# A change to a kernel

A Trainium2 kernel in raw Bass. Each change is traced through the code before it is run; then its result is given, and at the end why.

## The inputs

From the reference program:

~~~python
kernel_name = 'mk_decoder_postln_d4_seqx_r4_11e1e7'
~~~

The reference program's inputs, by name, type and shape:

~~~text
x: float32 [2, 1024, 256]
ctx_1024: float32 [2, 77, 256]
mask_S2_ik0: int32 [77]
mask_BxS2_bf0: bool [2, 77]
mask_Bx1xSxS2_ik1: int32 [2, 1, 1024, 77]
L0_attn_w_i: float32 [256]
L0_attn_w_f: float32 [256]
L0_attn_w_h: float32 [256]
L0_xattn_qkv_w: float32 [768, 256]
L0_xattn_proj_w: float32 [256, 256]
L0_xattn_proj_b: float32 [256]
L0_ffn_W_exp: float32 [256, 1024]
L0_ffn_b_exp: float32 [1024]
L0_ffn_up_weights: float32 [10, 512, 2, 2]
L0_ffn_up_bias: float32 [1024]
L0_ffn_down_weights: float32 [10, 512, 2, 2]
L0_ffn_W_con: float32 [1024, 256]
L0_ffn_b_con: float32 [256]
L0_ffn_down_bias: float32 [256]
L1_attn_Wq: float32 [256, 256]
L1_attn_bq: float32 [256]
L1_attn_Wk: float32 [256, 256]
L1_attn_bk: float32 [256]
L1_attn_Wv: float32 [256, 256]
L1_attn_bv: float32 [256]
L1_attn_Wo: float32 [256, 256]
L1_attn_bo: float32 [256]
L1_xattn_Wq: float32 [256, 256]
L1_xattn_Wk: float32 [256, 256]
L1_xattn_Wv: float32 [256, 256]
L1_xattn_Wo: float32 [256, 256]
L1_ffn_Wr: float32 [256, 8]
L1_ffn_Wg: float32 [8, 256, 512]
L1_ffn_Wu: float32 [8, 256, 512]
L1_ffn_Wd: float32 [8, 512, 256]
L1_ffn_Sg: float32 [256, 512]
L1_ffn_Su: float32 [256, 512]
L1_ffn_Sd: float32 [512, 256]
L2_attn_Wq: float32 [16, 16]
L2_attn_Wk: float32 [16, 16]
L2_attn_Wv: float32 [16, 16]
L2_attn_W_out: float32 [256, 256]
L2_attn_b_out: float32 [256]
L2_xattn_Wq: float32 [256, 64]
L2_xattn_bq: float32 [64]
L2_xattn_Wk: float32 [256, 64]
L2_xattn_bk: float32 [64]
L2_ffn_gate_W: float32 [256, 8]
L2_ffn_W1: float32 [8, 256, 128]
L2_ffn_b1: float32 [8, 128]
L2_ffn_W2: float32 [8, 128, 256]
L2_ffn_b2: float32 [8, 256]
L2_ffn_Ws1: float32 [256, 128]
L2_ffn_bs1: float32 [128]
L2_ffn_Ws2: float32 [128, 256]
L2_ffn_bs2: float32 [256]
L2_ffn_route_scale: float32 []
L3_attn_Wq: float32 [256, 256]
L3_attn_Wk: float32 [256, 256]
L3_attn_Wv: float32 [256, 256]
L3_attn_Wo: float32 [256, 256]
L3_xattn_Wq: float32 [256, 256]
L3_xattn_Wk: float32 [256, 256]
L3_xattn_Wv: float32 [256, 256]
L3_xattn_Wo: float32 [256, 256]
L3_ffn_router_w: float32 [256, 16]
L3_ffn_router_b: float32 [16]
L3_ffn_w1: float32 [16, 256, 512]
L3_ffn_b1: float32 [16, 512]
L3_ffn_w2: float32 [16, 512, 256]
L3_ffn_b2: float32 [16, 256]
~~~

## The kernel

This version passes the check below. Parts that the changes do not touch are left out, as marked.

~~~python
from contextlib import ExitStack
import concourse.bass as bass
from concourse import mybir
F32 = mybir.dt.float32
F32R = mybir.dt.float32r
BF16 = mybir.dt.bfloat16
I32 = mybir.dt.int32
U8 = mybir.dt.uint8
U32 = mybir.dt.uint32
ALU = mybir.AluOpType
ACT = mybir.ActivationFunctionType
AX = mybir.AxisListType
P = 128
D = 256
KT = D // P
NB = 2
S = 1024
T = NB * S
NT = T // P
CH = 512
NCH = T // CH
M = 77
H = 16
HD = D // H
HU = 4
# ... lines 26 to 37 left out
def named(**items):
    return type("Named", (), items)
def sems(nc, names):
    return named(**{n: nc.alloc_semaphore(f"{n}_{tag()}") for n in names.split()})
def sbuf(nc, st, name, shape, dt=F32):
    return st.enter_context(nc.sbuf_tensor(f"{name}_{tag()}", shape, dt))
def psum(nc, st, name, shape, dt=F32):
    return st.enter_context(nc.psum_tensor(f"{name}_{tag()}", shape, dt))
def over(ap, n):
    return ap.unsqueeze(1).broadcast_to([ap.shape[0], n, ap.shape[1]])
def last(ap, n):
    return ap.unsqueeze(2).broadcast_to([ap.shape[0], ap.shape[1], n])
def setup(nc, env, dram):
    with ExitStack() as st:
# ... lines 52 to 70 left out
        def _(pool):
# ... lines 72 to 100 left out
            pool.affine_select(out=env.window_qk[:, :], in_=env.window_qk[:, :], compare_op=ALU.is_ge, fill=MASKED,
# ... lines 102 to 113 stand in the diff
        stat = sbuf(nc, st, "stat", [P, 2, 6])
# ... lines 115 to 118 left out
        make = None
# ... lines 120 to 129 stand in the diff
                make(pool)
        def tokens(t):
            return rows(t) if rows else slice(t * P, (t + 1) * P)
# ... lines 133 to 135 left out
        def _(pe):
            def turn(t):
                pe.wait_ge(s.normed, t + 1)
                if t >= TRING:
                    pe.wait_ge(s.stored, t - TRING + 1)
# ... lines 141 to 146 stand in the diff
                mm = products(pe, t, y_ps[:, t % RING, 0:D], kept)
                if not kept:
                    for k in range(KT):
                        mm = pe.matmul(y_ps[:, t % RING, k * P:(k + 1) * P], env.xT[:, k, tokens(t)], env.ident[:, :],
                                       start=False, stop=True, skip_group_check=True)
# ... lines 152 to 159 stand in the diff
                dve.wait_ge(s.y_ready, t + 1)
                if kept:
                    if t >= RING:
                        dve.wait_ge(s.normed, t - RING + 1)
# ... lines 164 to 174 left out
            for t in range(NT):
# ... lines 176 to 183 left out
                if t >= 2:
                    dve.wait_ge(s.measured, t - 1)
                dve.bn_stats(stat[:, t % 2, :], summed_rows(t)).then_inc(s.stated, 1)
                if closing:
                    offset(t // 2 - 1)
# ... lines 189 to 194 stand in the diff
                act.wait_ge(s.spun, t + 1)
                act.activation(env.xT[:, :, tokens(t)], tr_ps[:, t % TRING, 0:D].rearrange("p (k n) -> p k n", k=KT), ACT.Copy)\
                   .then_inc(s.stored, 1)
# ... lines 198 to 210 left out
def turned(env, y):
    def products(pe, t, out, kept):
        for k in range(KT):
            mm = pe.matmul(out[:, k * P:(k + 1) * P], y(k, t), env.ident[:, :], start=(k == 0), stop=kept,
                           skip_group_check=True)
        return mm
    return products
# ... lines 218 to 220 left out
def folding(nc, env, st, dram, fold):
    SUB = 32
# ... lines 223 to 231 left out
    rows = sbuf(nc, st, "rows", [P, NB8, D + 1])
    mixed = sbuf(nc, st, "mixed", [P, NB8, D + 1])
    ups = sbuf(nc, st, "ups", [P, 3, NB8])
    A = psum(nc, st, "A", [P, NB8, D])
    B = psum(nc, st, "B", [P, NB8, D])
# ... lines 237 to 468 left out
def wide_cross(nc, env, dram, fold):
    scale = float(32 ** -0.5)
    NK = NB * M
    HT = NT // NB
# ... lines 473 to 483 left out
        sc = sbuf(nc, st, "sc", [P, HT, M])
# ... lines 485 to 604 left out
        row_norm(nc, env, proj, rows=rows, kept=False)
def butterfly_ffn(nc, env, dram, fold, ahead):
    NF = FF // P
# ... lines 608 to 716 left out
def stacked_attention(nc, env, dram, kind, scale, w_count, ahead=None):
    TL = S // P
    HALVES = S // CH
    TH = TL // HALVES
    RING = 3
    SLOTS = 3
    PROBS = 3
    LAG = 2
# ... lines 725 to 735 left out
    biased = "bv" in dram
# ... lines 737 to 766 left out
    for item in splits[0:8]:
# ... lines 768 to 773 left out
        for item in projections_due(c):
# ... lines 775 to 952 left out
                def group(step, p, c):
                    pack = steps[step % nS] if step is not None else []
                    chunk = chunks[c % nC] if c is not None else []
                    if pack:
                        g = step // nS
                        if step:
                            pe.wait_ge(s.exp_done, 2 * (step - 1) + p + 1)
                        if p == 0 and opens[step % nS]:
                            pe.wait_ge(c_loaded[half_of[step % nS]], 32 * (g + 1))
                    if chunk:
                        gm = c // nC
                        if p == 0 and c % nC == 0:
                            pe.wait_ge(*stacks_done(gm))
                            if gm == 0:
                                pe.wait_ge(s.opened, 16 * 2 * HU)
                                pe.wait_ge(s.opened_low, 16 * HU)
                        t, k0, k1, _ = chunk[0]
                        masked = kind == "causal" and k1 == (t + 1) * P
                    for side in range(2 if pack else 0):
                        j, lo, hi, _ = pack[0]
                        rows = slice(64 * side, 64 * (side + 1))
                        mm = pe.matmul(st_ps[:, p, side, 0:hi - lo], kst[rows, g % SLOTS, p, j * P:(j + 1) * P], qst[rows, g % SLOTS, p, lo:hi],
                                       start=True, stop=True, skip_group_check=True)
                        if side:
                            mm.then_inc(s.s_ready, 1)
                    for side in range(2 if chunk else 0):
                        key = ("piece", c, 2 * (1 - p) + side)
                        room(key)
                        rows = slice(64 * side, 64 * side + HP)
                        mm = pe.matmul(spot(key)[:, 0:k1 - k0], qst[rows, gm % SLOTS, 1 - p, t * P:(t + 1) * P],
                                       kst[rows, gm % SLOTS, 1 - p, k0:k1], start=True, stop=(not masked), skip_group_check=True)
                        if not masked:
                            mm.then_inc(s.dve_filled, 1)
                    for side in range(2 if chunk and masked else 0):
                        to = spot(("piece", c, 2 * (1 - p) + side))
                        pe.matmul(to[:, k1 - k0 - P:k1 - k0], env.identb[:, :], env.causal_qk[:, :], start=False, stop=True,
                                  skip_group_check=True).then_inc(s.dve_filled, 1)
# ... lines 990 to 1136 left out
                def turned(step):
                    hc = step // nS * HALVES + half_of[step % nS]
                    dve.wait_ge(s.av_done, step + 1)
                    if hc:
                        dve.wait_ge(s.divided, hc)
                    dve.transpose(byq[:, :], acc[:, :]).then_inc(s.turned, 1)
                    dve.wait_ge(s.turned, hc + 1)
                    dve.reciprocal(inv[:, :], byq[:, :].rearrange("p (n r) -> p n r", r=2 * HD)[:, :, HD]).then_inc(s.inverted, 1)
# ... lines 1145 to 1174 left out
        row_norm(nc, env, project, ahead=ahead)
def self_attention(nc, env, dram, kind, scale, weights, w_count, ahead=None, masks=None):
    TL = S // P
    HALVES = S // CH
    TH = TL // HALVES
    RING = 3
    SLOTS = 3
    PROBS = 3
    LAG = 2
# ... lines 1184 to 1190 left out
    biased = "bv" in dram
# ... lines 1192 to 1219 left out
        for what in ("keys", "queries"):
# ... lines 1221 to 1227 left out
        for item in projections_due(c):
# ... lines 1229 to 1242 left out
    with ExitStack() as st:
# ... lines 1244 to 1523 left out
                def turned(step):
                    hc = step // nS * HALVES + half_of[step % nS]
                    dve.wait_ge(s.av_done, step + 1)
                    if hc:
                        dve.wait_ge(s.divided, hc)
                    dve.transpose(byq[:, :], acc[:, :]).then_inc(s.turned, 1)
                    dve.wait_ge(s.turned, hc + 1)
                    dve.reciprocal(inv[:, :], byq[:, :].rearrange("p (n r) -> p n r", r=2 * HD)[:, :, HD]).then_inc(s.inverted, 1)
# ... lines 1532 to 1555 left out
        def project(pe, t, out, kept):
            for g in range(KT):
# ... lines 1558 to 1564 stand in the diff
    TL = S // P
# ... lines 1566 to 1568 left out
    HALVES = S // CH
# ... lines 1570 to 1582 left out
    with ExitStack() as st:
# ... lines 1584 to 1825 left out
        if G == 1:
            def project(pe, t, out, kept):
# ... lines 1828 to 1836 stand in the diff
    CT = 1024
    HV = CT // CH
    peel = NG - 2 * ((NG - 2) // 2)
    biased = "b1" in dram
    NW = 2 if glu else 1
    NWE = NW * KT * per * F + NF * D
    R = 2 if glu else 4
    with ExitStack() as st:
        y = sbuf(nc, st, "y", [P, KT, T])
        y_bias = sbuf(nc, st, "y_bias", [P, KT])
        with ExitStack() as inner:
            x_hi = sbuf(nc, inner, "x_hi", [P, KT, T], F32R)
# ... lines 1849 to 1856 stand in the diff
            before = sbuf(nc, inner, "before", [P, E, E])
            rank = sbuf(nc, inner, "rank", [P, NT, E])
            above = sbuf(nc, inner, "above", [P, NT, E])
            total = sbuf(nc, inner, "total", [P, NT])
# ... lines 1861 to 1866 left out
# ... lines 1867 to 1881 stand in the diff
# ... lines 1882 to 1884 left out
            def down_w(w, slot, f, m):
                at = NW * KT * per * F + f * D + m * P
                return w[:, slot, at:at + P]
            def bank(slot, half, f, ring):
                return ((slot * HV + half) * NF + f) % ring
            def turns(eng, first, turn):
                for i in range(peel):
                    turn(first + i, i, (first + i) % 2, (first + i) // 2 + 1)
                if NG > peel:
                    with eng.Fori(0, (NG - peel) // 2) as i:
                        for j in range(2):
                            k = i * 2 + (first + peel + j)
# ... lines 1897 to 1905 stand in the diff
                    sp.dma_start(b2[:, :], dram["b2"]).then_inc(s.loaded, 16)
                if "bs2" in dram:
                    sp.dma_start(y_bias[:, :], dram["bs2"]).then_inc(s.loaded, 16)
                opened = [False]
                for c in range(T // CT):
                    def turn(k, e, slot, uses):
                        sp.wait_ge(s.w_split, k + 1)
                        for a, n in enumerate(("W1", "Wu")[:NW]):
                            to = raw[:, slot, a * KT * per * F:(a + 1) * KT * per * F].rearrange("p (k f) -> p k f", k=KT)
                            sp.dma_start(to, dram[n][e].rearrange("(k p) f -> p k f", p=P)).then_inc(w_ready[slot], 16)
                        to = raw[:, slot, NW * KT * per * F:].rearrange("p (f n) -> p f n", n=D)
# ... lines 1917 to 1951 left out
# ... lines 1952 to 1962 stand in the diff
                mm.then_inc(s.turned, 1)
                pe.wait_ge(s.x_lo_ready, KT)
                pe.wait_ge(s.kept, 1)
                for c in range(T // CT):
# ... lines 1967 to 1977 left out
                    def down(k, slot, half, opens, closes):
                        pe.wait_ge(s.mul_done, (k * HV + half) * NF + (NF + 4))
                        for m in range(KT):
                            for f in range(NF):
                                for i, (w, h) in enumerate(((w_hi, hid_hi), (w_hi, hid_lo), (w_lo, hid_hi))):
                                    mm = pe.matmul(y_ps[:, half, m, :], down_w(w, slot, f, m), h[:, half, f, :],
                                                   start=(opens and f == 0 and i == 0), stop=(closes and f == NF - 1 and i == 2),
                                                   skip_group_check=True)
# ... lines 1986 to 2032 left out
            def _(dve):
                done = [0]
                def link(ins):
                    done[0] += 1
# ... lines 2037 to 2047 stand in the diff
                for k in range(KT):
                    dve.wait_ge(s.x_hi_ready, k + 1)
                    dve.tensor_tensor(x_lo[:, k, :], env.xT[:, k, :], x_hi[:, k, :].bitcast(F32), ALU.subtract).then_inc(s.x_lo_ready, 1)
                dve.wait_ge(s.acted, 1)
# ... lines 2052 to 2096 left out
def routed_moe(nc, env, dram, E, K, F, glu, shared, out=None, ahead=None):
    NF = F // P
    NW = 2 if glu else 1
    TB = P
    NBLK = (T * K + E * (TB - 1)) // TB
    TK = T * K
    KB = K.bit_length() - 1
    NWE = NW * KT * F + NF * D
    biased = not glu
    ROW = NWE + (NF if biased else 0)
    WB = 4 if glu else 6
    XB = 8
    AHEAD = 6
# ... lines 2110 to 2120 stand in the diff
        top = sbuf(nc, st, "top", [P, NT, 8])
        topi = sbuf(nc, st, "topi", [P, NT, 8], U32)
        total = sbuf(nc, st, "total", [P, NT])
        g = sbuf(nc, st, "g", [P, NT, K])
        idf = sbuf(nc, st, "idf", [P, NT, K])
        eq = sbuf(nc, st, "eq", [P, NT, K, E])
        prod = sbuf(nc, st, "prod", [P, NT, K, E])
# ... lines 2128 to 2132 left out
        end = sbuf(nc, st, "end", [P, E])
        begin = sbuf(nc, st, "begin", [P, E])
        slot_f = sbuf(nc, st, "slot_f", [P, NT, K])
        slot = sbuf(nc, st, "slot", [P, NT, K], I32)
        lane_i = sbuf(nc, st, "lane_i", [P, NT, K], I32)
# ... lines 2138 to 2150 stand in the diff
        blk = sbuf(nc, st, "blk", [1, NBLK])
        owner_f = sbuf(nc, st, "owner_f", [1, NBLK])
        owner = sbuf(nc, st, "owner", [1, NBLK], I32)
        dense = sbuf(nc, st, "dense", [P, NT, E])
        gT = sbuf(nc, st, "gT", [E, T])
# ... lines 2156 to 2159 left out
        hid = sbuf(nc, st, "hid", [P, 2, NF, CH if shared else TB])
        yb = sbuf(nc, st, "yb", [P, 4, D])
        room = sbuf(nc, st, "room", [P, RG * GT * K * D])
# ... lines 2163 to 2165 left out
        rstd = sbuf(nc, st, "rstd", [P, NT])
# ... lines 2167 to 2178 stand in the diff
                     "mixed measured rooted normed spun kept out_stored")
        w_ready = (s.w0, s.w1, s.w2, s.w3, s.w4, s.w5)
        x_ready = (s.x0, s.x1, s.x2, s.x3, s.x4, s.x5, s.x6, s.x7)
        stored = (s.stored0, s.stored1, s.stored2, s.stored3)
        got = (s.got0, s.got1, s.got2, s.got3)
        rows, ys = env.rows_dram, env.ys_dram
# ... lines 2185 to 2189 left out
        def down_w(src_w, f):
            at = NW * KT * F + f * D
# ... lines 2192 to 2200 stand in the diff
            sp.dma_start(rows.rearrange("(t p) d -> p t d", p=P), env.x[:, :, :]).then_inc(s.rows_stored, 16)
            sp.wait_ge(s.owner_ready, 1)
# ... lines 2203 to 2225 left out
        def _(pool):
            def iota(out, pattern, base, step):
                pool.iota(out, pattern, base=base, channel_multiplier=step, allow_small_or_imprecise_dtypes=True).then_inc(s.filled, 1)
            iota(e_id[:, :], [[1, E]], 0, 0)
# ... lines 2230 to 2239 stand in the diff
                    pool.wait_ge(s.t_ready, j - XB + 1)
                pool.indirect_dma_start(out=xb[:, j % XB, :], out_offset=None, in_=rows[:, :],
                                        in_offset=bass.IndirectOffsetOnAxis(ap=src[:, j:j + 1], axis=0)).then_inc(x_ready[j % XB], 16)
            pool.wait_ge(s.rows_stored, 16)
# ... lines 2244 to 2246 left out
            for j in range(NBLK):
                if j + AHEAD < NBLK:
                    fetch(j + AHEAD)
                pool.wait_ge(s.y_kept, j + 1)
                pool.indirect_dma_start(out=yk, out_offset=bass.IndirectOffsetOnAxis(ap=dst[:, j:j + 1], axis=0),
# ... lines 2252 to 2263 stand in the diff
                    if n >= 2:
# ... lines 2265 to 2270 left out
            def shared_down(c):
# ... lines 2272 to 2281 stand in the diff
                pe.wait_ge(s.shared_loaded, 16)
                shared_up(0)
            pe.wait_ge(s.sel_ready, 1)
            flat = sel[:, :, :].rearrange("p e t -> p (e t)")
            pe.matmul(C[:, 0, 0:TE], env.ones[:, :], flat, start=True, stop=True)
# ... lines 2287 to 2313 stand in the diff
                    pe.wait_ge(s.t_kept, j - 1)
# ... lines 2315 to 2317 left out
            def lift(j):
# ... lines 2319 to 2326 left out
                for a in range(NW):
                    for f in range(NF):
                        for k in range(KT):
                            mm = pe.matmul(A[:, j % 2 * 2 + a, f * TB:(f + 1) * TB], up_w(w[:, j % WB], a, k, f), xbT[:, j % 2, k, :],
                                           start=(k == 0), stop=(k == KT - 1), skip_group_check=True)
# ... lines 2332 to 2343 stand in the diff
            for j in range(NBLK):
                if j + 1 < NBLK:
                    spin(j + 1)
# ... lines 2347 to 2352 stand in the diff
                pe.wait_ge(s.normed, t + 1)
                if t >= 2:
                    pe.wait_ge(s.kept, t - 1)
                for k in range(KT):
                    mm = pe.transpose(B[:, t % 2, k * P:(k + 1) * P], env.x[:, t, k * P:(k + 1) * P], env.ident[:, :])
                mm.then_inc(s.spun, 1)
        @block.scalar
# ... lines 2360 to 2368 stand in the diff
                    act_e.activation(act[:, c % 2, f, :], A[:, n % 2 * 2, :], ACT.Silu).then_inc(s.s_act, 1)
            def turn(j):
                act_e.wait_ge(s.t_ready, j + 1)
# ... lines 2372 to 2405 left out
        def _(dve):
            done = [0]
            def link(ins):
                done[0] += 1
                ins.then_inc(s.chain, 1)
                dve.wait_ge(s.chain, done[0])
            def glu_up(c):
                for f in range(NF):
                    n = c * NF + f
                    dve.wait_ge(s.s_act, n + 1)
# ... lines 2416 to 2427 stand in the diff
            link(dve.tensor_tensor(sc[:, :, :], sc[:, :, :], last(rowmax[:, :], E), ALU.subtract))
            dve.wait_ge(s.acted, 1)
# ... lines 2430 to 2433 left out
            dve.wait_ge(s.chain, done[0])
            for t in range(NT):
                ins = dve.max_index(topi[:, t, :], top[:, t, :], sc[:, t, :])
# ... lines 2437 to 2447 stand in the diff
            link(dve.tensor_tensor_scan(upto[:, :, :].rearrange("p e t -> p (e t)"), fresh[:, :, :].rearrange("p e t -> p (e t)"),
                                        C[:, 0, 0:TE], 0.0, ALU.mult, ALU.add))
            link(dve.tensor_scalar(cnt_i[:, :], upto[:, :, NT - 1], float(TB - 1), None, ALU.add))
            link(dve.tensor_scalar(cnt_i[:, :], cnt_i[:, :], -TB, None, ALU.bitwise_and))
# ... lines 2452 to 2461 stand in the diff
                                   upto[:, :, :].rearrange("p e t -> p t e").unsqueeze(2).broadcast_to([P, NT, K, E]), ALU.mult))
# ... lines 2463 to 2467 left out
            link(dve.tensor_copy(home[:, :, :], home_i[:, :, :]))
# ... lines 2469 to 2500 stand in the diff
                    glu_up(c + 2)
            def hold(j):
# ... lines 2503 to 2509 stand in the diff
                    if j >= 2:
                        dve.wait_ge(s.down_done, j - 1)
                    dve.tensor_tensor(hid[:, j % 2, :, 0:TB], act[:, j % 2, :, 0:TB],
# ... lines 2513 to 2518 stand in the diff
                link(dve.reciprocal(rstd[:, t0:t0 + GT], std[:, t0:t0 + GT]))
                for t in range(t0, t0 + GT):
                    dve.tensor_scalar(env.x[:, t, :], z[:, t, :], mv[:, t, 0:1], rstd[:, t:t + 1], ALU.subtract, ALU.mult).then_inc(s.normed, 1)
# ... lines 2522 to 2537 left out
def decoder(nc, d, out, stages=STAGES):
    def group(prefix):
        return {n[len(prefix):]: a for n, a in d.items() if n.startswith(prefix)}
    def space(prefix):
        return named(**group(prefix))
    with ExitStack() as st:
        env = named(
            w_ready=nc.alloc_semaphore("w_ready"), w3=sbuf(nc, st, "w3", [P, 3, KT, D]), pad_dram=d["pad_mask"],
            pad_qk=sbuf(nc, st, "pad_qk", [P, NB, M], BF16), pad_kq=sbuf(nc, st, "pad_kq", [M, NB, 1]), sel16=sbuf(nc, st, "sel16", [P, HU]), sel8=sbuf(nc, st, "sel8", [P, HU]),
# ... lines 2547 to 2552 stand in the diff
        setup(nc, env, space("in_"))
# ... lines 2554 to 2578 left out
        def cross_weights(prefix, to):
            def load(sp):
                sp.dma_start(to, d[prefix + "W"]).then_inc(env.w_ready, 16)
            return load
        def first_attentions():
# ... lines 2584 to 2595 stand in the diff
                seen_kq = sbuf(nc, ms, "seen_kq", [M, NB, S], BF16)
                wx = sbuf(nc, ms, "wx", [P, d["L3x_W"].shape[1]])
                def masks(st):
# ... lines 2599 to 2607 left out
                    def make(pool):
# ... lines 2609 to 2611 left out
                        pool.tensor_scalar(seen_kq[:, :, :], raw_kq[:, :, :], 0, NEG, ALU.is_equal, ALU.mult)
# ... lines 2613 to 2619 stand in the diff
                with nc.cleanup_on_exit():
# ... lines 2621 to 2657 left out
    lane = np.arange(P)
# ... lines 2659 to 2692 left out
    none = np.zeros(D, a["L3_attn_Wq"].dtype)
# ... lines 2694 to 2696 left out
        none = np.zeros(D, wq.dtype)
# ... lines 2698 to 2717 left out
    for n, m, sm, rows in (("W1", "W1", "Ws1", False), ("W2", "W2", "Ws2", True)):
# ... lines 2719 to 2745 left out
~~~

## The check

Each version is built for the chip and then run in the instruction-level simulator with its race detector on. The run must end, and the outputs must be finite and agree with the reference within bounds. A version can fail by a data race, a semaphore race, a deadlock, NaN or inf, wrong values, a read of memory that it has not written, or a refusal by the build. The simulator fills memory that was never written with NaN and refuses most reads of bytes that still belong to an earlier tile.

## Change 1, to the kernel above

~~~diff
--- before.py
+++ after.py
@@ -102,12 +102,13 @@
                                base=WIN, pattern=[[-1, WINQ]], channel_multiplier=1).then_inc(s.shaped, 1)
             pool.affine_select(out=env.window_kq[:, :], in_=env.window_kq[:, :], compare_op=ALU.is_ge, fill=MASKED,
                                base=WIN - 1, pattern=[[-1, WINQ]], channel_multiplier=1).then_inc(s.shaped, 1)
-def row_norm(nc, env, products, rows=None, kept=True, ahead=None, masks=None):
-    RING = 6
+def row_norm(nc, env, products, rows=None, kept=True, ahead=None, masks=None, route=None):
+    RING = 5 if route else 6
     TRING = 2
     LAG = 5
     with ExitStack() as st:
-        s = sems(nc, "y_ready summed stated measured rooted inverted shifted normed spun stored")
+        s = sems(nc, "y_ready summed stated measured rooted inverted shifted normed spun stored router_loaded logits_ready")
+        log_ps = psum(nc, st, "log_ps", [P, CH]) if route else None
         y_ps = psum(nc, st, "y_ps", [P, RING, CH])
         tr_ps = psum(nc, st, "tr_ps", [P, TRING, CH])
         z = sbuf(nc, st, "z", [P, RING, D])
@@ -120,10 +121,17 @@
         if masks:
             ahead, make = masks(st)
         block = st.enter_context(nc.Block())
-        if ahead:
+        if ahead or route:
             @block.sync
             def _(sp):
-                ahead(sp)
+                if route:
+                    sp.dma_start(env.wr[:, :, 0:route.E], route.Wr).then_inc(s.router_loaded, 16)
+                    if route.b is not None:
+                        sp.dma_start(env.rb[:, 0:route.E], route.b.partition_broadcast(P)).then_inc(s.router_loaded, 16)
+                if ahead:
+                    ahead(sp)
+                if route:
+                    sp.wait_ge(s.router_loaded, 16 * (1 + (route.b is not None)))
         if make:
             @block.gpsimd
             def _(pool):
@@ -141,6 +149,15 @@
                 for k in range(KT):
                     mm = pe.transpose(tr_ps[:, t % TRING, k * P:(k + 1) * P], env.x[:, t, k * P:(k + 1) * P], env.ident[:, :])
                 mm.then_inc(s.spun, 1)
+            def score(t):
+                if t == 0:
+                    pe.wait_ge(s.router_loaded, 16)
+                pe.wait_ge(s.stored, t + 1)
+                for k in range(KT):
+                    mm = pe.matmul(log_ps[:, t * route.E:(t + 1) * route.E], env.xT[:, k, tokens(t)], env.wr[:, k, 0:route.E],
+                                   start=(k == 0), stop=(k == KT - 1), skip_group_check=True)
+                if t == NT - 1:
+                    mm.then_inc(s.logits_ready, 1)
             for t in range(NT):
                 if t >= RING:
                     pe.wait_ge(s.summed if kept else s.normed, t - RING + 1)
@@ -152,8 +169,14 @@
                 mm.then_inc(s.y_ready, 1)
                 if t >= LAG:
                     turn(t - LAG)
+                if route and t >= LAG + 3:
+                    score(t - LAG - 3)
             for t in range(NT - LAG, NT):
                 turn(t)
+                if route:
+                    score(t - 3)
+            for t in range(NT - 3 if route else NT, NT):
+                score(t)
         @block.vector
         def _(dve):
             def add(t):
@@ -189,6 +212,9 @@
             measure(NT - 1)
             invert(NT // 2 - 1)
             offset(NT // 2 - 1)
+            if route:
+                dve.wait_ge(s.logits_ready, 1)
+                dve.tensor_copy(env.logits[:, 0:NT * route.E], log_ps[:, 0:NT * route.E])
         @block.scalar
         def _(act):
             def store(t):
@@ -1558,7 +1584,7 @@
                 mm = pe.matmul(out, o[:, g, t * P:(t + 1) * P], wo[:, g, :], start=(g == 0), stop=(g == KT - 1), skip_group_check=True)
             return mm
         row_norm(nc, env, project, ahead=ahead, masks=masks)
-def cross_attention(nc, env, dram, kind, hd, scale, weights, w_count, mask=None, ahead=None):
+def cross_attention(nc, env, dram, kind, hd, scale, weights, w_count, mask=None, ahead=None, route=None):
     G = HD // hd
     NX = H // G // HU
     VW = 2 * HD
@@ -1828,9 +1854,9 @@
                 for g in range(KT):
                     mm = pe.matmul(out, o[:, g, t * P:(t + 1) * P], wo[:, g, :], start=(g == 0), stop=(g == KT - 1), skip_group_check=True)
                 return mm
-            row_norm(nc, env, project, ahead=ahead)
+            row_norm(nc, env, project, ahead=ahead, route=route)
         else:
-            row_norm(nc, env, turned(env, lambda k, t: o[:, k, t * P:(t + 1) * P]), ahead=ahead)
+            row_norm(nc, env, turned(env, lambda k, t: o[:, k, t * P:(t + 1) * P]), ahead=ahead, route=route)
 def moe(nc, env, dram, E, F, topk, glu, score, shared, per=1, ahead=None):
     NF = per * F // P
     NG = (E + shared) // per
@@ -1849,8 +1875,6 @@
             x_lo = sbuf(nc, inner, "x_lo", [P, KT, T], F32R)
             gT = sbuf(nc, inner, "gT", [E, T])
             b2 = sbuf(nc, inner, "b2", [E, D])
-            wr = sbuf(nc, inner, "wr", [P, KT, E])
-            rb = sbuf(nc, inner, "rb", [P, E])
             rs = sbuf(nc, inner, "rs", [P, 1])
             sc = sbuf(nc, inner, "sc", [P, NT, E])
             rowmax = sbuf(nc, inner, "rowmax", [P, NT])
@@ -1867,15 +1891,15 @@
             hid_hi = sbuf(nc, inner, "hid_hi", [P, HV, NF, CH], F32R)
             hid_lo = sbuf(nc, inner, "hid_lo", [P, HV, NF, CH], F32R)
             beats = y[:, :, :].rearrange("p k t -> p (k t)")[:, 0:NT * E * E].rearrange("p (t a b) -> p t a b", a=E, b=E)
-            s = sems(nc, "loaded ones_ready before_ready x_hi_ready x_lo_ready logit_ready chain acted gate_ready turned kept stored "
+            s = sems(nc, "loaded ones_ready before_ready x_hi_ready x_lo_ready chain acted gate_ready turned kept stored "
                          "w_ready0 w_ready1 g_ready0 g_ready1 w_hi_done w_split hid_ready hid_free act_ready gated hid_hi_done "
                          "mul_done y_done chunk_done")
             hid_ps = psum(nc, inner, "hid_ps", [P, R, NW, CH])
             y_ps = psum(nc, inner, "y_ps", [P, HV, KT, CH])
-            log_ps = hid_ps[:, 0, 0, 0:NT * E].rearrange("p (t e) -> p t e", e=E)
+            logits = env.logits[:, 0:NT * E].rearrange("p (t e) -> p t e", e=E)
             gT_ps = y_ps[0:E].rearrange("e h m n -> e (h m n)")
             block = inner.enter_context(nc.Block())
-            loads = 1 + ("router_b" in dram) + ("route_scale" in dram) + ("b2" in dram) + ("bs2" in dram)
+            loads = ("route_scale" in dram) + ("b2" in dram) + ("bs2" in dram)
             w_ready = (s.w_ready0, s.w_ready1)
             g_ready = (s.g_ready0, s.g_ready1)
             gates = dram["gates"].rearrange("(g e) t -> g e t", e=per)
@@ -1897,9 +1921,6 @@
                             turn(k, i * 2 + (peel + j), (first + peel + j) % 2, i + ((first + peel + j) // 2 + 1))
             @block.sync
             def _(sp):
-                sp.dma_start(wr[:, :, :], dram["Wr"].rearrange("(k p) n -> p k n", p=P)).then_inc(s.loaded, 16)
-                if "router_b" in dram:
-                    sp.dma_start(rb[:, :], dram["router_b"].partition_broadcast(P)).then_inc(s.loaded, 16)
                 if "route_scale" in dram:
                     sp.dma_start(rs[:, :], dram["route_scale"].partition_broadcast(P)).then_inc(s.loaded, 16)
                 if "b2" in dram:
@@ -1952,11 +1973,6 @@
             @block.tensor
             def _(pe):
                 pe.wait_ge(s.loaded, 16 * loads)
-                for t in range(NT):
-                    for k in range(KT):
-                        mm = pe.matmul(log_ps[:, t, :], env.xT[:, k, t * P:(t + 1) * P], wr[:, k, :],
-                                       start=(k == 0), stop=(k == KT - 1))
-                mm.then_inc(s.logit_ready, 1)
                 pe.wait_ge(s.gate_ready, 1)
                 for t in range(NT):
                     mm = pe.transpose(gT_ps[:, t * P:(t + 1) * P], sc[:, t, :], env.ident[:, :])
@@ -2037,11 +2053,7 @@
                     ins.then_inc(s.chain, 1)
                     dve.wait_ge(s.chain, done[0])
                 dve.wait_ge(s.loaded, 16 * loads)
-                dve.wait_ge(s.logit_ready, 1)
-                if "router_b" in dram:
-                    link(dve.tensor_tensor(sc[:, :, :], log_ps, over(rb[:, :], NT), ALU.add))
-                else:
-                    link(dve.tensor_copy(sc[:, :, :], log_ps))
+                link(dve.tensor_copy(sc[:, :, :], logits))
                 if score == "softmax":
                     link(dve.tensor_reduce(rowmax[:, :], sc[:, :, :], AX.X, ALU.max))
                     link(dve.tensor_tensor(sc[:, :, :], sc[:, :, :], last(rowmax[:, :], E), ALU.subtract))
@@ -2110,11 +2122,14 @@
     TE = NT * E
     GT = 4
     RG = 4 if glu else 3
-    RK = min(K, 2)
+    HALF = mybir.dt.float16
+    if biased:
+        order = [("drop", 0)] + [x for n in range(NT) for x in (("drop", n + 1), ("z", n))] + [("drop", n) for n in range(NT + 1, NBLK)]
+    else:
+        order = [("z", n) for n in range(NT)] + [("drop", n) for n in range(NBLK)]
+    spot = {item: n for n, item in enumerate(order)}
     with ExitStack() as st:
         z = sbuf(nc, st, "z", [P, NT, D])
-        wr = sbuf(nc, st, "wr", [P, KT, E])
-        rb = sbuf(nc, st, "rb", [P, E])
         b2 = sbuf(nc, st, "b2", [E, D])
         sc = sbuf(nc, st, "sc", [P, NT, E])
         rowmax = sbuf(nc, st, "rowmax", [P, NT])
@@ -2138,13 +2153,14 @@
         lane = sbuf(nc, st, "lane", [P, NT, K])
         home_i = sbuf(nc, st, "home_i", [P, NT, K], I32)
         home = sbuf(nc, st, "home", [P, NT, K])
-        pair = sbuf(nc, st, "pair", [P, NT, K])
+        token = sbuf(nc, st, "token", [P, NT])
+        choice = sbuf(nc, st, "choice", [P, K])
+        hit = sbuf(nc, st, "hit", [P, K, NBLK])
         lanes_n = sbuf(nc, st, "lanes_n", [P, TB])
         homes_n = sbuf(nc, st, "homes_n", [P, NBLK])
         spare = sbuf(nc, st, "spare", [P, NBLK])
         who = sbuf(nc, st, "who", [P, NBLK])
         none = sbuf(nc, st, "none", [P, NBLK])
-        src_i = sbuf(nc, st, "src_i", [P, NBLK], U32)
         src = sbuf(nc, st, "src", [P, NBLK], U32)
         dst = sbuf(nc, st, "dst", [P, NBLK], U32)
         e_id = sbuf(nc, st, "e_id", [P, E])
@@ -2167,12 +2183,14 @@
         sw = w[:, WB - 1]
         past = xb[0:1].rearrange("p n d -> p (n d)")[:, 0:NBLK * E].rearrange("p (n e) -> p n e", e=E)
         yg = room[:, :].rearrange("p (t k d) -> p t k d", k=K, d=D)
-        in_lane = room[:, 0:RK * NT * TB].rearrange("p (k t n) -> p k t n", k=RK, t=NT)
-        in_home = room[:, RK * NT * TB:RK * NT * (TB + NBLK)].rearrange("p (k t n) -> p k t n", k=RK, t=NT)
+        half_words = room[:, 0:K * NT * (TB + 2 * NBLK) // 2].bitcast(HALF)
+        in_lane = half_words[:, 0:K * NT * TB].rearrange("p (k t n) -> p k t n", k=K, t=NT)
+        in_home = half_words[:, K * NT * TB:K * NT * (TB + NBLK)].rearrange("p (k t n) -> p k t n", k=K, t=NT)
+        named_home = half_words[:, K * NT * (TB + NBLK):].rearrange("p (k t n) -> p k t n", k=K, t=NT)
         A = psum(nc, st, "A", [P, 4, CH])
         B = psum(nc, st, "B", [P, 2, CH])
         C = psum(nc, st, "C", [P, 2, CH])
-        s = sems(nc, "loaded shared_loaded filled logit_ready rows_stored chain acted sel_ready ranked marked listed "
+        s = sems(nc, "loaded shared_loaded filled rows_stored chain acted sel_ready ranked marked weighted listed "
                      "lists_ready owner_ready dense_ready gT_ready gT_kept z_ready z_added s_up s_act s_hid "
                      "w0 w1 w2 w3 w4 w5 x0 x1 x2 x3 x4 x5 x6 x7 t_ready t_kept up_ready act_ready "
                      "hid_ready down_done y_kept stored0 stored1 stored2 stored3 got0 got1 got2 got3 "
@@ -2192,9 +2210,7 @@
             return src_w[:, at:at + D]
         @block.sync
         def _(sp):
-            sp.dma_start(wr[:, :, :], dram["Wr"]).then_inc(s.loaded, 16)
             if biased:
-                sp.dma_start(rb[:, :], dram["router_b"].partition_broadcast(P)).then_inc(s.loaded, 16)
                 sp.dma_start(b2[:, :], dram["b2"]).then_inc(s.loaded, 16)
             if shared:
                 sp.dma_start(sw[:, 0:NWE], dram["S"]).then_inc(s.shared_loaded, 16)
@@ -2230,10 +2246,11 @@
             iota(blk[:, :], [[TB, NBLK]], 0, 0)
             iota(lanes_n[:, :], [[1, TB]], 0, 0)
             iota(homes_n[:, :], [[1, NBLK]], 0, 0)
-            iota(pair[:, :, :], [[P * K, NT], [1, K]], 1, K)
-            iota(spare[:, :], [[TB, NBLK]], TK + 1, 1)
+            iota(token[:, :], [[P, NT]], 1, 1)
+            iota(choice[:, :], [[1, K]], 0, 0)
+            iota(spare[:, :], [[TB, NBLK]], TK + K, 1)
             pool.memset(fresh[:, :, :], 1.0).then_inc(s.filled, 1)
-            pool.wait_ge(s.filled, 7)
+            pool.wait_ge(s.filled, 8)
             pool.memset(fresh[:, :, 0:1], 0.0).then_inc(s.filled, 1)
             def fetch(j):
                 if j >= XB:
@@ -2252,12 +2269,12 @@
                                         in_=yb[:, j % 4, :], in_offset=None).then_inc(stored[j % 4], 16)
         @block.tensor
         def _(pe):
-            pe.wait_ge(s.loaded, 16 * (1 + 2 * biased))
-            for t in range(NT):
-                for k in range(KT):
-                    mm = pe.matmul(B[:, 0, t * E:(t + 1) * E], env.xT[:, k, t * P:(t + 1) * P], wr[:, k, :],
-                                   start=(k == 0), stop=(k == KT - 1), skip_group_check=True)
-            mm.then_inc(s.logit_ready, 1)
+            def room_c(item):
+                n = spot[item]
+                if n >= 2:
+                    what, i = order[n - 2]
+                    pe.wait_ge(s.y_kept if what == "drop" else s.z_added, i + 1)
+                return C[:, n % 2, 0:D]
             def shared_up(c):
                 for f in range(NF):
                     n = c * NF + f
@@ -2272,10 +2289,9 @@
                 pe.wait_ge(s.s_hid, (c + 1) * NF)
                 for i in range(CH // P):
                     t = c * (CH // P) + i
-                    if t >= 2:
-                        pe.wait_ge(s.z_added, t - 1)
+                    to = room_c(("z", t))
                     for f in range(NF):
-                        mm = pe.matmul(C[:, t % 2, 0:D], hid[:, c % 2, f, i * P:(i + 1) * P], down_w(sw, f),
+                        mm = pe.matmul(to, hid[:, c % 2, f, i * P:(i + 1) * P], down_w(sw, f),
                                        start=(f == 0), stop=(f == NF - 1))
                     mm.then_inc(s.z_ready, 1)
             if shared:
@@ -2287,27 +2303,28 @@
             pe.matmul(C[:, 1, 0:TE], env.after[:, :], flat, start=True, stop=True).then_inc(s.ranked, 1)
             if shared:
                 shared_up(1)
+            if biased:
+                pe.wait_ge(s.dense_ready, 1)
+                for t in range(NT):
+                    mm = pe.transpose(A[0:E, t // 4, t % 4 * P:(t % 4 + 1) * P], dense[:, t, :], env.ident[:, :])
+                mm.then_inc(s.gT_ready, 1)
             for k in range(K):
-                pe.wait_ge(s.marked, k + 1)
+                pe.wait_ge(s.marked, K + k + 1)
+                pe.wait_ge(s.weighted, k + 1)
                 for t in range(NT):
-                    mm = pe.matmul(B[:, 1, 0:NBLK], in_lane[:, k % RK, t, :], in_home[:, k % RK, t, :],
-                                   start=(k == 0 and t == 0), stop=(k == K - 1 and t == NT - 1))
-                mm.then_inc(s.listed, 1)
+                    mm = pe.matmul(B[:, 1, k * NBLK:(k + 1) * NBLK], in_lane[:, k, t, :], named_home[:, k, t, :],
+                                   start=(t == 0), stop=(t == NT - 1), skip_group_check=True)
+            mm.then_inc(s.listed, 1)
             if shared:
                 for c in range(NCH):
                     shared_down(c)
                     if c + 2 < NCH:
                         shared_up(c + 2)
-            if biased:
-                pe.wait_ge(s.dense_ready, 1)
-                for t in range(NT):
-                    mm = pe.transpose(A[0:E, t // 4, t % 4 * P:(t % 4 + 1) * P], dense[:, t, :], env.ident[:, :])
-                mm.then_inc(s.gT_ready, 1)
-                pe.wait_ge(s.gT_kept, 1)
-                for t in range(NT):
-                    if t >= 2:
-                        pe.wait_ge(s.z_added, t - 1)
-                    pe.matmul(C[:, t % 2, 0:D], gT[:, t * P:(t + 1) * P], b2[:, :], start=True, stop=True).then_inc(s.z_ready, 1)
+            def settle(t):
+                to = room_c(("z", t))
+                if t == 0:
+                    pe.wait_ge(s.loaded, 16)
+                pe.matmul(to, gT[:, t * P:(t + 1) * P], b2[:, :], start=True, stop=True).then_inc(s.z_ready, 1)
             def spin(j):
                 pe.wait_ge(x_ready[j % XB], 16 * (j // XB + 1))
                 if j >= 2:
@@ -2332,12 +2349,9 @@
                 mm.then_inc(s.up_ready, 1)
             def drop(j):
                 pe.wait_ge(s.hid_ready, j + 1)
-                if j >= 2:
-                    pe.wait_ge(s.y_kept, j - 1)
-                else:
-                    pe.wait_ge(s.z_added, NT)
+                to = room_c(("drop", j))
                 for f in range(NF):
-                    mm = pe.matmul(C[:, j % 2, 0:D], hid[:, j % 2, f, 0:TB], down_w(w[:, j % WB], f),
+                    mm = pe.matmul(to, hid[:, j % 2, f, 0:TB], down_w(w[:, j % WB], f),
                                    start=(f == 0), stop=(f == NF - 1))
                 mm.then_inc(s.down_done, 1)
             spin(0)
@@ -2347,6 +2361,8 @@
                 lift(j)
                 if j:
                     drop(j - 1)
+                    if biased and 0 <= j - 2 < NT:
+                        settle(j - 2)
             drop(NBLK - 1)
             pe.wait_ge(s.t_kept, NBLK)
             for t in range(NT if out is None else 0):
@@ -2360,9 +2376,21 @@
         def _(act_e):
             act_e.wait_ge(s.chain, 3)
             act_e.activation(sc[:, :, :], sc[:, :, :], ACT.Exp).then_inc(s.acted, 1)
+            def weights():
+                for k in range(K):
+                    act_e.wait_ge(s.marked, k + 1)
+                    for t in range(NT):
+                        a = act_e.activation(named_home[:, k, t, :], in_home[:, k, t, :], ACT.Copy, scale=token[:, t:t + 1])
+                    a.then_inc(s.weighted, 1)
+            if biased:
+                act_e.wait_ge(s.gT_ready, 1)
+                act_e.activation(gT[:, :], A[0:E].rearrange("e a n -> e (a n)"), ACT.Copy).then_inc(s.gT_kept, 1)
+                weights()
             if shared:
                 for n in range(NCH * NF):
                     c, f = n // NF, n % NF
+                    if n == 2 * NF:
+                        weights()
                     act_e.wait_ge(s.s_up, n + 1)
                     if c >= 2 and f == 0:
                         act_e.wait_ge(s.z_ready, (c - 1) * (CH // P))
@@ -2416,12 +2444,9 @@
                     if c >= 2 and f == 0:
                         dve.wait_ge(s.z_ready, (c - 1) * (CH // P))
                     dve.tensor_tensor(hid[:, c % 2, f, :], act[:, c % 2, f, :], A[:, n % 2 * 2 + 1, :], ALU.mult).then_inc(s.s_hid, 1)
-            logits = B[:, 0, 0:NT * E].rearrange("p (t e) -> p t e", e=E)
-            dve.wait_ge(s.loaded, 16 * (1 + 2 * biased))
-            dve.wait_ge(s.filled, 8)
-            dve.wait_ge(s.logit_ready, 1)
+            logits = env.logits[:, 0:NT * E].rearrange("p (t e) -> p t e", e=E)
             if biased:
-                link(dve.tensor_tensor(sc[:, :, :], logits, over(rb[:, :], NT), ALU.add))
+                link(dve.tensor_tensor(sc[:, :, :], logits, over(env.rb[:, 0:E], NT), ALU.add))
             else:
                 link(dve.tensor_copy(sc[:, :, :], logits))
             link(dve.tensor_reduce(rowmax[:, :], sc[:, :, :], AX.X, ALU.max))
@@ -2437,11 +2462,18 @@
                 done[0] += 1
                 ins.then_inc(s.chain, 1)
             dve.wait_ge(s.chain, done[0])
+            dve.wait_ge(s.filled, 9)
             link(dve.tensor_copy(idf[:, :, :], topi[:, :, 0:K]))
             link(dve.tensor_tensor(eq[:, :, :, :], idf[:, :, :].unsqueeze(3).broadcast_to([P, NT, K, E]),
                                    e_id[:, :].unsqueeze(1).unsqueeze(1).broadcast_to([P, NT, K, E]), ALU.is_equal))
             dve.tensor_reduce(sel[:, :, :].rearrange("p e t -> p t e"), eq[:, :, :, :].rearrange("p t k e -> p t e k"),
                               AX.X, ALU.add).then_inc(s.sel_ready, 1)
+            link(dve.tensor_reduce(total[:, :], top[:, :, 0:K], AX.X, ALU.add))
+            link(dve.reciprocal(total[:, :], total[:, :]))
+            link(dve.tensor_tensor(g[:, :, :], top[:, :, 0:K], last(total[:, :], K), ALU.mult))
+            if biased:
+                link(dve.tensor_tensor(prod[:, :, :, :], eq[:, :, :, :], g[:, :, :].unsqueeze(3).broadcast_to([P, NT, K, E]), ALU.mult))
+                dve.tensor_reduce(dense[:, :, :], prod[:, :, :, :].rearrange("p t k e -> p t e k"), AX.X, ALU.add).then_inc(s.dense_ready, 1)
             if shared:
                 glu_up(0)
             dve.wait_ge(s.ranked, 1)
@@ -2452,10 +2484,6 @@
             link(dve.tensor_copy(cnt[:, :], cnt_i[:, :]))
             link(dve.tensor_tensor_scan(end[:, :], env.ones[:, 0:E], cnt[:, :], 0.0, ALU.mult, ALU.add))
             link(dve.tensor_tensor(begin[:, :], end[:, :], cnt[:, :], ALU.subtract))
-            link(dve.tensor_tensor(past[:, :, :], end[0:1, :].unsqueeze(1).broadcast_to([1, NBLK, E]),
-                                   blk[:, :].unsqueeze(2).broadcast_to([1, NBLK, E]), ALU.is_le))
-            link(dve.tensor_reduce(owner_f[:, :], past[:, :, :], AX.X, ALU.add))
-            dve.tensor_scalar(owner[:, :], owner_f[:, :], float(E - 1), None, ALU.min).then_inc(s.owner_ready, 1)
             link(dve.tensor_tensor(upto[:, :, :], upto[:, :, :], C[:, 1, 0:TE].rearrange("p (e t) -> p e t", e=E), ALU.add))
             link(dve.tensor_tensor(upto[:, :, :], upto[:, :, :], last(begin[:, :], NT), ALU.add))
             link(dve.tensor_tensor(prod[:, :, :, :], eq[:, :, :, :],
@@ -2469,32 +2497,29 @@
             if shared:
                 glu_up(1)
             for k in range(K):
-                if k >= RK:
-                    dve.wait_ge(s.listed, k - RK + 1)
-                r = k % RK
-                link(dve.tensor_tensor(in_home[:, r], last(home[:, :, k], NBLK), over(homes_n[:, :], NT), ALU.is_equal))
-                link(dve.tensor_tensor(in_home[:, r], in_home[:, r], last(pair[:, :, k], NBLK), ALU.mult))
-                dve.tensor_tensor(in_lane[:, r], last(lane[:, :, k], TB), over(lanes_n[:, :], NT), ALU.is_equal).then_inc(s.marked, 1)
-            dve.wait_ge(s.listed, K)
-            link(dve.tensor_copy(who[:, :], B[:, 1, 0:NBLK]))
-            link(dve.tensor_scalar(src_i[:, :], who[:, :], -1.0, 0.0, ALU.add, ALU.max))
-            link(dve.tensor_scalar(src[:, :], src_i[:, :], KB, None, ALU.logical_shift_right))
+                dve.tensor_tensor(in_home[:, k], last(home[:, :, k], NBLK), over(homes_n[:, :], NT), ALU.is_equal).then_inc(s.marked, 1)
+            link(dve.tensor_tensor(past[:, :, :], end[0:1, :].unsqueeze(1).broadcast_to([1, NBLK, E]),
+                                   blk[:, :].unsqueeze(2).broadcast_to([1, NBLK, E]), ALU.is_le))
+            link(dve.tensor_reduce(owner_f[:, :], past[:, :, :], AX.X, ALU.add))
+            dve.tensor_scalar(owner[:, :], owner_f[:, :], float(E - 1), None, ALU.min).then_inc(s.owner_ready, 1)
+            for k in range(K):
+                dve.tensor_tensor(in_lane[:, k], last(lane[:, :, k], TB), over(lanes_n[:, :], NT), ALU.is_equal).then_inc(s.marked, 1)
+            dve.wait_ge(s.listed, 1)
+            found = B[:, 1, 0:K * NBLK].rearrange("p (k n) -> p k n", k=K)
+            link(dve.tensor_reduce(who[:, :], found.rearrange("p k n -> p n k"), AX.X, ALU.add))
+            link(dve.tensor_scalar(src[:, :], who[:, :], -1.0, 0.0, ALU.add, ALU.max))
+            link(dve.tensor_scalar(hit[:, :, :], found, 0.0, None, ALU.is_gt))
+            link(dve.tensor_tensor(hit[:, :, :], hit[:, :, :], last(choice[:, :], NBLK), ALU.mult))
             link(dve.tensor_scalar(none[:, :], who[:, :], 0.0, None, ALU.is_equal))
             link(dve.tensor_tensor(none[:, :], none[:, :], spare[:, :], ALU.mult))
-            dve.scalar_tensor_tensor(out=dst[:, :], in0=who[:, :], scalar=-1.0, in1=none[:, :], op0=ALU.add, op1=ALU.add)\
+            link(dve.scalar_tensor_tensor(out=none[:, :], in0=who[:, :], scalar=float(K), in1=none[:, :], op0=ALU.mult, op1=ALU.add))
+            link(dve.tensor_reduce(who[:, :], hit[:, :, :].rearrange("p k n -> p n k"), AX.X, ALU.add))
+            dve.scalar_tensor_tensor(out=dst[:, :], in0=who[:, :], scalar=float(-K), in1=none[:, :], op0=ALU.add, op1=ALU.add)\
                .then_inc(s.lists_ready, 1)
-            link(dve.tensor_reduce(total[:, :], top[:, :, 0:K], AX.X, ALU.add))
-            link(dve.reciprocal(total[:, :], total[:, :]))
-            link(dve.tensor_tensor(g[:, :, :], top[:, :, 0:K], last(total[:, :], K), ALU.mult))
-            if biased:
-                link(dve.tensor_tensor(prod[:, :, :, :], eq[:, :, :, :], g[:, :, :].unsqueeze(3).broadcast_to([P, NT, K, E]), ALU.mult))
-                dve.tensor_reduce(dense[:, :, :], prod[:, :, :, :].rearrange("p t k e -> p t e k"), AX.X, ALU.add).then_inc(s.dense_ready, 1)
-                dve.wait_ge(s.gT_ready, 1)
-                dve.tensor_copy(gT[:, :], A[0:E].rearrange("e a n -> e (a n)")).then_inc(s.gT_kept, 1)
             def settle(t):
                 dve.wait_ge(s.z_ready, t + 1)
-                dve.tensor_tensor(z[:, t, :], C[:, t % 2, 0:D], env.x[:, t, :], ALU.add).then_inc(s.z_added, 1)
-            for c in range(NCH):
+                dve.tensor_tensor(z[:, t, :], C[:, spot[("z", t)] % 2, 0:D], env.x[:, t, :], ALU.add).then_inc(s.z_added, 1)
+            for c in range(NCH if shared else 0):
                 for i in range(CH // P):
                     settle(c * (CH // P) + i)
                 if shared and c + 2 < NCH:
@@ -2503,7 +2528,7 @@
                 dve.wait_ge(s.down_done, j + 1)
                 if j >= 4:
                     dve.wait_ge(stored[j % 4], 16 * (j // 4))
-                dve.tensor_copy(yb[:, j % 4, :], C[:, j % 2, 0:D]).then_inc(s.y_kept, 1)
+                dve.tensor_copy(yb[:, j % 4, :], C[:, spot[("drop", j)] % 2, 0:D]).then_inc(s.y_kept, 1)
             for j in range(NBLK):
                 if glu:
                     dve.wait_ge(s.act_ready, j + 1)
@@ -2513,6 +2538,8 @@
                                       A[:, j % 2 * 2 + 1, :].rearrange("p (f n) -> p f n", f=NF), ALU.mult).then_inc(s.hid_ready, 1)
                 if j:
                     hold(j - 1)
+                    if biased and 0 <= j - 2 < NT:
+                        settle(j - 2)
             hold(NBLK - 1)
             def normalise(t0):
                 dve.wait_ge(s.rooted, t0 // GT + 1)
@@ -2547,6 +2574,7 @@
             rows_dram=d["rows_dram"], ys_dram=d["ys_dram"],
             xT=sbuf(nc, st, "xT", [P, KT, T]), x=sbuf(nc, st, "x", [P, NT, D]), ctxT=sbuf(nc, st, "ctxT", [P, KT, NB * M]),
             ident=sbuf(nc, st, "ident", [P, P]), identb=sbuf(nc, st, "identb", [P, P], BF16),
+            wr=sbuf(nc, st, "wr", [P, KT, 16]), rb=sbuf(nc, st, "rb", [P, 16]), logits=sbuf(nc, st, "logits", [P, NT * 16]),
             eps=sbuf(nc, st, "eps", [P, 1]), ones=sbuf(nc, st, "ones", [P, P]), after=sbuf(nc, st, "after", [P, P]),
             causal_qk=sbuf(nc, st, "causal_qk", [P, P], BF16), causal_kq=sbuf(nc, st, "causal_kq", [P, P], BF16),
             window_qk=sbuf(nc, st, "window_qk", [P, WINQ], BF16), window_kq=sbuf(nc, st, "window_kq", [P, WINQ], BF16))
@@ -2584,12 +2612,14 @@
             with ExitStack() as ws:
                 wx = sbuf(nc, ws, "wx", [P, d["L1x_W"].shape[1]])
                 stacked_attention(nc, env, group("L1a_"), "causal", float(HD ** -0.5), 48, ahead=cross_weights("L1x_", wx[:, :]))
-                cross_attention(nc, env, group("L1x_"), "xcausal", HD, float(HD ** -0.5), wx[:, :], 64)
+                cross_attention(nc, env, group("L1x_"), "xcausal", HD, float(HD ** -0.5), wx[:, :], 64,
+                                route=named(Wr=d["L1f_Wr"], E=8, b=None))
         def middle_attentions():
             wx = env.w3[:, :, :, :].rearrange("p a k n -> p (a k n)")[:, 0:d["L2x_W"].shape[1]]
             stacked_attention(nc, env, group("L2a_"), "full", float(D ** -0.5), 112, ahead=cross_weights("L2x_", wx))
             mask = named(qk=staticmethod(lambda b, t: env.pad_qk[:, b, :]), kq=staticmethod(lambda b: env.pad_kq[:, b, :]))
-            cross_attention(nc, env, group("L2x_"), "xpad", HD // 2, float(8 ** -0.5), wx, 128, mask)
+            cross_attention(nc, env, group("L2x_"), "xpad", HD // 2, float(8 ** -0.5), wx, 128, mask,
+                            route=named(Wr=d["L2f_Wr"].rearrange("(k p) n -> p k n", p=P), E=8, b=None))
         def last_attentions(more):
             with ExitStack() as ms:
                 seen_qk = sbuf(nc, ms, "seen_qk", [P, NB, S // P, M], BF16)
@@ -2613,7 +2643,8 @@
                     return load, make
                 self_attention(nc, env, group("L3a_"), "window", float(HD ** -0.5), self_weights(more), 160, masks=masks)
                 mask = named(qk=staticmethod(lambda b, t: seen_qk[:, b, t, :]), kq=staticmethod(lambda b, lo, hi: seen_kq[:, b, lo:hi]))
-                cross_attention(nc, env, group("L3x_"), "xmask", HD, float(HD ** -0.5), wx[:, :], 176, mask)
+                cross_attention(nc, env, group("L3x_"), "xmask", HD, float(HD ** -0.5), wx[:, :], 176, mask,
+                                route=named(Wr=d["L3f_Wr"], E=16, b=d["L3f_router_b"]))
         def last_layers():
             with ExitStack() as ws:
                 more = sbuf(nc, ws, "more", [P, d["L3a_W2"].shape[1]])
~~~

### Trace

**Step 1. Inventory.**
- `row_norm`: new `route`; RING 5; one-bank `log_ps`; semaphores `router_loaded`, `logits_ready`; sync DMAs into `env.wr`, `env.rb`; PE `score`; DVE copy to `env.logits`.
- `cross_attention`: passes `route`.
- `moe`: router loads and logit matmuls removed; `sc` comes from `env.logits`.
- `routed_moe`: fp16 `in_lane`, `in_home`, `named_home` inside `room`; `token`, `choice`, `hit` replace `pair`, `src_i`; ACT `weights()`; PE `room_c`, `order`, `settle`; `gT` copied by ACT; `past`/`owner` moved.
- `decoder`: `env.wr`, `env.rb`, `env.logits`; three routes, the last with E=16 and `b=d["L3f_router_b"]`.

**Step 2. PSUM of `row_norm`.** With a route, 1 + 5 + 2 = 8 banks, exactly the eight that exist. `log_ps` needs NT*E = 256 fp32 at most, inside 512. Each `score(t)` runs two matmuls, start then stop, on its own columns. A later start clears bits and not data, and earlier groups are finished by then, so the packing holds.

**Step 3. Can RING = LAG = 5 or the scores deadlock?** PE at t=5 waits `summed` 1, emits y, then `turn(0)` waits `normed` 1. DVE's add(5) waits `normed` 1, which needs the statistics of the first two pairs, not add(5); the visible `offset(t // 2 - 1)` serves pair 0 about t=2 or 3. Part of that DVE loop is left out.

Scores: t=8 gives score(0), t=15 gives score(7); the tail t=11..15 gives 8..12; the last loop gives 13..15. All 16 appear. At t, `turn(t-5)` already waits `stored` ≥ t-6, and `score(t-8)` needs only t-7. In the tail `turn(t)` needs t-1 and the score t-2. No new cycle.

**Step 4. Is the router weight present at score(0)?** The sync engine issues `sp.dma_start(env.wr...).then_inc(s.router_loaded, 16)`, and, if `route.b is not None`, a second `dma_start(env.rb...).then_inc(s.router_loaded, 16)`, with no wait between. PE waits `pe.wait_ge(s.router_loaded, 16)`.

For L1 and L2, b is None: only one DMA raises the semaphore, so 16 means all of `wr`. For L3x, two DMAs in flight share it, with a total of 32. The Trainium skill's DMA page says each engine posts its own +1, an HWDGE DMA that uses k engines has the other 16-k written at once, and two in-flight DMAs on one semaphore can reach the count before the first has landed. Issue order on the sync queue does not repair this, since the same page says that completion is not FIFO per issuing engine.

Example: 10 increments from `wr` and 6 from `rb` make 16 with six engines of `wr` outstanding. PE would then read `env.wr[:, k, 0:16]` unfilled in part.

Does another line close it? Before `score(0)` PE waits `stored` 1, which concerns ACT and `xT`. The sync wait for 32 stands after the issues and does not gate PE; only the end of the block does. Nothing orders PE behind the whole `wr` load. The removed code waited for the total, `16 * (1 + 2 * biased)`. The wait at 16 can be met by different increments.

**Step 5. `rb` and `logits` across blocks.** Sync ends with a wait for 32 when b exists, so `env.rb` is complete before the block closes. DVE writes the logits after `logits_ready`, on the last PE matmul. Both are read in the following stage.

**Step 6. `moe`.** `loads` loses one for Wr and one for router_b, matching the two removed DMAs. `log_ps` no longer aliases `hid_ps`, and `logits` keeps the [P, NT, E] view.

**Step 7. `filled`.** Iotas: e_id, blk, lanes_n, homes_n, token, choice, spare = 7, plus a memset = 8; the pool waits 8 and the second memset makes 9. DVE's wait for 9 stands before `e_id` is read. ACT's `token` read follows `marked`, hence that wait.

**Step 8. Room and precision.** For E=16, K=4 as a trial, NBLK = (8192+2032)//128 = 79. Words used: 4*16*(128+158)/2 = 9152, against 3*4*4*256 = 12288. Tokens reach 2048, exact in fp16. B bank 1 takes 316 columns.

For a used slot dst = (token+1)*K - K + k; for an empty one it is spare - K, which starts at TK. Both agree with the old lists.

**Step 9. Order of `marked` and `weighted`.** DVE raises `marked` K times for `in_home`, then K times for `in_lane`. ACT waits k+1; PE waits K+k+1 and `weighted` k+1. In the shared path ACT runs 2*NF activations first; PE issued `shared_up(1)` before its list waits, so DVE's `glu_up(1)` is fed and no loop arises.

**Step 10. PE's `gT_kept` wait.** `settle` has no such wait of its own, but `lift`, which reuses A, keeps one for j < 2, ahead of the first `settle`. ACT issues the gT copy before `weights()`, and PE waits all K `weighted` before either. ScalarE is a strict FIFO by the skill's PSUM page, which is about its queue; this rests on ACT's later increments following its earlier work, and the biased `hold`/`drop` path is later still. A lesser suspicion.

**Step 11. C slots.** The biased order is drop0, drop1, z0, drop2, z1, ..., drop16, z15, drop17. PE at j=2 does drop(1), settle(0); at j=17 drop(16), settle(15). DVE's hold and settle follow the same order. Each item waits for item n-2. The first two items come after DVE's reads of C, through `marked` or `lists_ready`.

**Step 12. Weighing.** Space grows by about 1.2 KiB in `env`, partly paid for by removed tiles; the total cannot be formed here. The `router_loaded` wait at 16, with two unordered 16-increment DMAs in the L3x route, is structural: every build of that layer contains it. The ambiguous wait is forecast to be reported as a semaphore race; the `wr` data race is its consequence. What remains open is whether the detector treats the two loads on one queue as ordered.

Verdict before the run: it fails with a semaphore race (chance of passing: 24 in 100).

### Result

The version failed with a semaphore race.

~~~text
SemaphoreRace: PE (I-26077) waits for semaphore $167 router_loaded_747 >= 16, which can be met by SP (I-26035) (incremented it to 16) and also by SP (I-26036) (incremented it to 32): on hardware the wait may pass after either.
~~~

## Trying a fix

Step 4 found this. SP (I-26035) and SP (I-26036) are the `env.wr` and `env.rb` loads of the L3x route, bringing `router_loaded_747` to 16 and 32; PE (I-26077) is the wait in `score(0)`. The repair makes PE wait for both loads.

~~~diff
--- before.py
+++ after.py
@@ -152,5 +152,5 @@
             def score(t):
                 if t == 0:
-                    pe.wait_ge(s.router_loaded, 16)
+                    pe.wait_ge(s.router_loaded, 16 * (1 + (route.b is not None)))
                 pe.wait_ge(s.stored, t + 1)
                 for k in range(KT):
~~~

At 32 every increment of both loads is counted, so none can stand in for another and all of `env.wr` has landed; with `b` None the count stays 16. Both loads are issued before `ahead(sp)`, with no wait on PE, so no cycle arises. No space is added. The risk is a second fault that this one hid, in the rebuilt `routed_moe`: its `room` views or its C slots. Chance of passing: 82 in 100.

The patched version passed the check.

The pass confirms that a wait for the full count removes the ambiguity; the patched version was not run on a chip. It cures the fault. In the L3x route `score(0)` now also waits for the `env.rb` load, which PE does not read; the L1x and L2x routes still wait for 16. The second fault that the forecast allowed for did not show.

## Why change 1 failed

The deciding rule is in the message: a wait must not be one that different increments can meet. The Trainium skill's DMA page agrees: only the full count of the DMAs in flight on one semaphore says that each has landed. Before the change `routed_moe` waited for its total, `16 * (1 + 2 * biased)`. By that page a chip could be harmed too, since the matmuls could read `env.wr` partly unfilled.

The trace in hindsight. The trace's forecast was right, and by the right cause. Step 4 decided it: it set PE's wait against the total and excluded the L1 and L2 routes because their `b` is None.

The message settles the doubt left in step 12: for this wait the detector does not treat the increments of these two loads on one queue as ordered. Step 3 rested partly on the DVE loop that is left out, and step 8 used K=4 as a trial value. The lesser suspicion in step 10 falls away: `lift` keeps PE's wait for `gT_kept`, ahead of its first matmul into A and of the first `settle`.

To carry over. Where a change moves DMA loads onto a shared semaphore, compare each consumer's wait with the sum of all increments that can be in flight there, in every optional branch. A wait for less than that sum does not identify which load has landed, even when one queue issued both. An increment may be left out of the count when it is ordered after the wait, or after the increments that the wait counts.
